# The perceptron's PSUM bank assignment, its semaphore counts, and the order of its layers for the last pairs

A Trainium2 kernel in raw Bass, reviewed for correctness before it was run.

## The reference

~~~python
import numpy as np
import jax
import jax.numpy as jnp
def _softmax(x, axis=-1):
    return jax.nn.softmax(x, axis=axis)
def _gelu(x):
    return jax.nn.gelu(x, approximate=True)
def _silu(x):
    return jax.nn.silu(x)
def _sigmoid(x):
    return jax.nn.sigmoid(x)
def _layernorm(x, axis=-1, eps=1e-05):
    m = jnp.mean(x, axis=axis, keepdims=True)
    v = jnp.var(x, axis=axis, keepdims=True)
    return (x - m) / jnp.sqrt(v + eps)
def _scatter_add(tgt, idx, src, axis=0):
    return tgt.at[idx].add(src)
def _segment_sum(src, seg, n):
    return jax.ops.segment_sum(src, seg, n)
kernel_name = 'mk_dlrm_tower_d1_rec_r8_fe4bda'
def setup_inputs(seed: int=0):
    np.random.seed(seed)
    _w = jnp.asarray
    def _rec_inputs():
        import jax
        import jax.numpy as jnp
        _tk = jax.random.key(seed)
        ids = jnp.stack([jax.random.randint(jax.random.fold_in(_tk, 200 + f), (2048,), 0, v, jnp.int32) for f, v in enumerate([12500, 12500, 1250, 125000, 1000, 1000, 1000, 1250, 1000, 1000, 1000, 1000, 1250, 12500, 1000, 1250, 1000, 1250, 1000, 1000, 12500, 1000, 12500, 1250, 12500, 1250])], axis=1)
        tbl_0 = 0.05 * jax.random.normal(jax.random.fold_in(_tk, 500 + 0), (12500, 128), jnp.float32)
        tbl_1 = 0.05 * jax.random.normal(jax.random.fold_in(_tk, 500 + 1), (12500, 128), jnp.float32)
        tbl_2 = 0.05 * jax.random.normal(jax.random.fold_in(_tk, 500 + 2), (1250, 128), jnp.float32)
        tbl_3 = 0.05 * jax.random.normal(jax.random.fold_in(_tk, 500 + 3), (125000, 128), jnp.float32)
        tbl_4 = 0.05 * jax.random.normal(jax.random.fold_in(_tk, 500 + 4), (1000, 128), jnp.float32)
        tbl_5 = 0.05 * jax.random.normal(jax.random.fold_in(_tk, 500 + 5), (1000, 128), jnp.float32)
        tbl_6 = 0.05 * jax.random.normal(jax.random.fold_in(_tk, 500 + 6), (1000, 128), jnp.float32)
        tbl_7 = 0.05 * jax.random.normal(jax.random.fold_in(_tk, 500 + 7), (1250, 128), jnp.float32)
        tbl_8 = 0.05 * jax.random.normal(jax.random.fold_in(_tk, 500 + 8), (1000, 128), jnp.float32)
        tbl_9 = 0.05 * jax.random.normal(jax.random.fold_in(_tk, 500 + 9), (1000, 128), jnp.float32)
        tbl_10 = 0.05 * jax.random.normal(jax.random.fold_in(_tk, 500 + 10), (1000, 128), jnp.float32)
        tbl_11 = 0.05 * jax.random.normal(jax.random.fold_in(_tk, 500 + 11), (1000, 128), jnp.float32)
        tbl_12 = 0.05 * jax.random.normal(jax.random.fold_in(_tk, 500 + 12), (1250, 128), jnp.float32)
        tbl_13 = 0.05 * jax.random.normal(jax.random.fold_in(_tk, 500 + 13), (12500, 128), jnp.float32)
        tbl_14 = 0.05 * jax.random.normal(jax.random.fold_in(_tk, 500 + 14), (1000, 128), jnp.float32)
        tbl_15 = 0.05 * jax.random.normal(jax.random.fold_in(_tk, 500 + 15), (1250, 128), jnp.float32)
        tbl_16 = 0.05 * jax.random.normal(jax.random.fold_in(_tk, 500 + 16), (1000, 128), jnp.float32)
        tbl_17 = 0.05 * jax.random.normal(jax.random.fold_in(_tk, 500 + 17), (1250, 128), jnp.float32)
        tbl_18 = 0.05 * jax.random.normal(jax.random.fold_in(_tk, 500 + 18), (1000, 128), jnp.float32)
        tbl_19 = 0.05 * jax.random.normal(jax.random.fold_in(_tk, 500 + 19), (1000, 128), jnp.float32)
        tbl_20 = 0.05 * jax.random.normal(jax.random.fold_in(_tk, 500 + 20), (12500, 128), jnp.float32)
        tbl_21 = 0.05 * jax.random.normal(jax.random.fold_in(_tk, 500 + 21), (1000, 128), jnp.float32)
        tbl_22 = 0.05 * jax.random.normal(jax.random.fold_in(_tk, 500 + 22), (12500, 128), jnp.float32)
        tbl_23 = 0.05 * jax.random.normal(jax.random.fold_in(_tk, 500 + 23), (1250, 128), jnp.float32)
        tbl_24 = 0.05 * jax.random.normal(jax.random.fold_in(_tk, 500 + 24), (12500, 128), jnp.float32)
        tbl_25 = 0.05 * jax.random.normal(jax.random.fold_in(_tk, 500 + 25), (1250, 128), jnp.float32)
        _rk = jax.random.fold_in(_tk, 7)
        r_dense_features = 7.22013e-05 + 1.00017 * jax.random.normal(jax.random.fold_in(_rk, 101), (2048, 128), jnp.float32)
        W_top1 = 0.0456912 * jax.random.normal(jax.random.fold_in(_tk, 801), (479, 512), jnp.float32)
        W_top2 = 0.0441942 * jax.random.normal(jax.random.fold_in(_tk, 802), (512, 256), jnp.float32)
        W_top3 = 0.0625 * jax.random.normal(jax.random.fold_in(_tk, 803), (256, 1), jnp.float32)
        b_top1 = jnp.zeros((512,), jnp.float32)
        b_top2 = jnp.zeros((256,), jnp.float32)
        return (r_dense_features, ids, tbl_0, tbl_1, tbl_2, tbl_3, tbl_4, tbl_5, tbl_6, tbl_7, tbl_8, tbl_9, tbl_10, tbl_11, tbl_12, tbl_13, tbl_14, tbl_15, tbl_16, tbl_17, tbl_18, tbl_19, tbl_20, tbl_21, tbl_22, tbl_23, tbl_24, tbl_25, W_top1, b_top1, W_top2, b_top2, W_top3)
    r_dense_features, ids, tbl_0, tbl_1, tbl_2, tbl_3, tbl_4, tbl_5, tbl_6, tbl_7, tbl_8, tbl_9, tbl_10, tbl_11, tbl_12, tbl_13, tbl_14, tbl_15, tbl_16, tbl_17, tbl_18, tbl_19, tbl_20, tbl_21, tbl_22, tbl_23, tbl_24, tbl_25, W_top1, b_top1, W_top2, b_top2, W_top3 = _rec_inputs()
    def _L0_rec_setup():
        import jax, jax.numpy as jnp
        import numpy as np
        FEATURE_NUM = 27
        key = jax.random.key(seed)
        k1, k2 = jax.random.split(key)
        B, N, D = (8192, FEATURE_NUM - 1, 128)
        dense_features = jax.random.normal(k1, (B, D), dtype=jnp.float32)
        sparse_features = jax.random.normal(k2, (B, N, D), dtype=jnp.float32)
        return {'dense_features': dense_features, 'sparse_features': sparse_features}
    _L0_rec_all = _L0_rec_setup()
    _L0_rec_in = {k: v for k, v in _L0_rec_all.items() if k in ()}
    del _L0_rec_all
    return {'r_dense_features': r_dense_features, 'ids': ids, 'tbl_0': tbl_0, 'tbl_1': tbl_1, 'tbl_2': tbl_2, 'tbl_3': tbl_3, 'tbl_4': tbl_4, 'tbl_5': tbl_5, 'tbl_6': tbl_6, 'tbl_7': tbl_7, 'tbl_8': tbl_8, 'tbl_9': tbl_9, 'tbl_10': tbl_10, 'tbl_11': tbl_11, 'tbl_12': tbl_12, 'tbl_13': tbl_13, 'tbl_14': tbl_14, 'tbl_15': tbl_15, 'tbl_16': tbl_16, 'tbl_17': tbl_17, 'tbl_18': tbl_18, 'tbl_19': tbl_19, 'tbl_20': tbl_20, 'tbl_21': tbl_21, 'tbl_22': tbl_22, 'tbl_23': tbl_23, 'tbl_24': tbl_24, 'tbl_25': tbl_25, 'W_top1': W_top1, 'b_top1': b_top1, 'W_top2': W_top2, 'b_top2': b_top2, 'W_top3': W_top3}
def reference(r_dense_features, ids, tbl_0, tbl_1, tbl_2, tbl_3, tbl_4, tbl_5, tbl_6, tbl_7, tbl_8, tbl_9, tbl_10, tbl_11, tbl_12, tbl_13, tbl_14, tbl_15, tbl_16, tbl_17, tbl_18, tbl_19, tbl_20, tbl_21, tbl_22, tbl_23, tbl_24, tbl_25, W_top1, b_top1, W_top2, b_top2, W_top3):
    import jax
    import jax.numpy as jnp
    def _L0_rec_ref(dense_features, sparse_features):
        import jax, jax.numpy as jnp
        import numpy as np
        FEATURE_NUM = 27
        combined = jnp.concatenate([dense_features[:, None, :], sparse_features], axis=1)
        interactions = jnp.einsum('bfd,bgd->bfg', combined, combined)
        iu, ju = jnp.triu_indices(FEATURE_NUM, k=1)
        return interactions[:, iu, ju]
    e = jnp.stack([tbl_0[ids[:, 0]], tbl_1[ids[:, 1]], tbl_2[ids[:, 2]], tbl_3[ids[:, 3]], tbl_4[ids[:, 4]], tbl_5[ids[:, 5]], tbl_6[ids[:, 6]], tbl_7[ids[:, 7]], tbl_8[ids[:, 8]], tbl_9[ids[:, 9]], tbl_10[ids[:, 10]], tbl_11[ids[:, 11]], tbl_12[ids[:, 12]], tbl_13[ids[:, 13]], tbl_14[ids[:, 14]], tbl_15[ids[:, 15]], tbl_16[ids[:, 16]], tbl_17[ids[:, 17]], tbl_18[ids[:, 18]], tbl_19[ids[:, 19]], tbl_20[ids[:, 20]], tbl_21[ids[:, 21]], tbl_22[ids[:, 22]], tbl_23[ids[:, 23]], tbl_24[ids[:, 24]], tbl_25[ids[:, 25]]], axis=1)
    z = _L0_rec_ref(r_dense_features, e)
    z = z.reshape(z.shape[0], -1)
    h = jnp.concatenate([z, r_dense_features], axis=1)
    h = jnp.maximum(h @ W_top1 + b_top1, 0.0)
    h = jnp.maximum(h @ W_top2 + b_top2, 0.0)
    y = h @ W_top3
    return y
_drawn_inputs = setup_inputs
def setup_inputs(seed=0):
    import zlib
    import numpy as np
    out = dict(_drawn_inputs(seed))
    spreads = {'b_top1': (0.0, 0.1), 'b_top2': (0.0, 0.1)}
    factors = {}
    for name, (base, spread) in spreads.items():
        noise = np.random.default_rng([zlib.crc32(name.encode()), seed]).standard_normal(out[name].shape)
        drawn = base * np.exp(spread * noise) if base else spread * noise
        out[name] = jnp.asarray(drawn.astype(out[name].dtype))
    for name, factor in factors.items():
        out[name] = (out[name] * factor).astype(out[name].dtype)
    return out
~~~

## The kernel before

This version passed the check below.

~~~python
from contextlib import ExitStack
import concourse.bass as bass
from concourse import mybir
F32 = mybir.dt.float32
F32R = mybir.dt.float32r
U32 = mybir.dt.uint32
I32 = mybir.dt.int32
ACT = mybir.ActivationFunctionType
ALU = mybir.AluOpType
P = 128
NT = 26
NF = NT + 1
OH = 7
NX = NF - OH
S = 4
Q = P // S
TPP = 2
CW = TPP * P
STEPS = 8
GQ = TPP * Q // STEPS
TG = 4
NTG = -(-NX // TG)
NK = (NF - 1) // 2
ROW = NF - 1
KT = 3
FPK = NF // KT
KP = FPK * NK
PLANES = 2
PIECES = [(0, 0, NF), (1, 0, 2 * NF), (2, 32, 64), (2, 64, 3 * NF), (3, 64, 4 * NF)]
assert all(first >= NF * (s - 1) or s < PLANES for s, first, _ in PIECES)
assert all(first <= NF * s or (s, 32, first) in PIECES for s, first, _ in PIECES)
OH_HALVES = [(0, -(-OH // 2)), (-(-OH // 2), OH)]
assert OH <= STEPS
SCHEDULE = []
for _k in range(STEPS):
    _tl, _part = divmod(_k, STEPS // TPP)
    _turns = [("turn", _tl, j) for j in range(NTG)] if _part == STEPS // TPP - 1 else []
    if _k < OH:
        SCHEDULE.append(("pick", _k))
    if _k == STEPS // TPP + 2:
        SCHEDULE.append(("mlp2",))
    SCHEDULE += _turns[:2] + [("dots", _k)] + _turns[2:]
    if _k == STEPS // TPP + 1:
        SCHEDULE.append(("mlp1",))
SCHEDULE.insert(len(SCHEDULE) - 1, ("mlp3",))
SCHEDULE_0 = [w for w in SCHEDULE if w[0][:3] != "mlp"]
H = STEPS // TPP
DOTS = [("dots", k) for k in range(STEPS)]
PICKS = [("pick", k) for k in range(OH)]
LAST_TURNS = [("turn", TPP - 1, j) for j in range(NTG)]
FIRST_TILE = SCHEDULE[:SCHEDULE.index(("dots", H))]
REST = [w for two in zip(DOTS[H:], PICKS[H + 1:]) for w in two] + DOTS[OH - 1:] + [("mlp1",)]
INFLOW = [w for w in SCHEDULE if w[0] in ("pick", "turn")]
TP = len(INFLOW)
WITH_EXTRA = 1
EXTRA = 2
EXTRA_PICKS = [("pick", OH + k) for k in range(EXTRA)]
def with_extra(works):
    at = works.index(("pick", OH - 1)) + 1
    return works[:at] + EXTRA_PICKS + works[at:]
assert EXTRA % 2 == 0
def extras(v):
    return EXTRA if isinstance(v, int) and v == WITH_EXTRA else 0
def extras_before(v):
    return 0 if isinstance(v, int) and v <= WITH_EXTRA else EXTRA
def inflow(v):
    return with_extra(INFLOW) if extras(v) else INFLOW
def groups_before(v):
    return v * TP + extras_before(v)
def picks_before(v):
    return v * OH + extras_before(v)
def wait_above_zero(eng, sem, count):
    if not isinstance(count, int) or count > 0:
        eng.wait_ge(sem, count)
def dlrm_tower(nc, dense, dense_cols, ids, ids_rows, ids_extra_row, gathered, picked, w1_pairs, w1_dense, b1, w2, b2, w3, z_dram,
               out):
    B, D = dense.shape
    TILES = B // P
    NP = TILES // TPP
    N1 = w1_dense.shape[1]
    N2 = w2.shape[1]
    M1 = N1 // P
    M2 = N2 // P
    MLP = M1 + M2 + 1
    V = picked[0].shape[0]
    VC = 8
    VP = V // VC
    HALF = VC // 2
    assert D == P and V == VP * VC and VP <= P and NF * NK == NF * (NF - 1) // 2
    with ExitStack() as ctx:
        def sb(name, shape, dt=F32):
            return ctx.enter_context(nc.sbuf_tensor(name, shape, dt))
        def psum(name, shape):
            return ctx.enter_context(nc.psum_tensor(name, shape, F32))
        def sem(name):
            return ctx.enter_context(nc.semaphore(name))
        ident = sb("ident", [P, P])
        idx = sb("idx", [P, TPP, NT], U32)
        x = sb("x", [P, TPP, NX, D])
        table_hl = sb("table_hl", [P, OH, VC, 2, D], F32R)
        row_id = sb("row_id", [P, VC])
        ids_b = sb("ids_b", [P, OH, CW], I32)
        onehot = sb("onehot", [P, VC, CW], F32R)
        xt = sb("xt", [P, 2, CW, NF])
        zs = sb("zs", [P, 2, PLANES, NF, TPP, Q])
        zt = sb("zt", [P, KT + 1, CW])
        zt_hl = sb("zt_hl", [P, 2, KT + 1, CW], F32R)
        w1_hl = sb("w1_hl", [P, 2, KT + 1, N1], F32R)
        w2_sb = sb("w2_sb", [P, M1, N2])
        w3_sb = sb("w3_sb", [P, M2])
        b1_sb = sb("b1_sb", [P, M1])
        b2_sb = sb("b2_sb", [P, M2])
        h1 = sb("h1", [P, M1, CW])
        h2 = sb("h2", [P, M2, CW])
        h2w = sb("h2w", [P, CW])
        ones = sb("ones", [P, 1])
        y_sb = sb("y_sb", [1, 2, CW])
        TD = VC * D
        zs_room = [zs[:, i].rearrange("p r g t q -> p (r g t q)") for i in range(2)]
        w1_raw = zs_room[1][:, 0:(KT + 1) * N1].rearrange("p (k n) -> p k n", k=KT + 1)
        xt_room = xt[0:VP, 1].rearrange("p b f -> p (b f)")
        IN_XT = CW * NF // TD
        ids_extra = zs_room[1][:, (KT + 1) * N1:(KT + 1) * N1 + EXTRA * CW].bitcast(I32)\
            .rearrange("p (k n) -> p k n", k=EXTRA)
        assert (OH - IN_XT) * TD <= PLANES * NF * TPP * Q
        assert (KT + 1) * N1 + EXTRA * CW <= PLANES * NF * TPP * Q
        assert EXTRA == 2 and (KT + 1) * CW == TD and M1 * CW == TD and (KT + 1) * N1 == 2 * TD
        raws = [xt_room[:, k * TD:(k + 1) * TD] for k in range(IN_XT)]
        raws += [zs_room[0][0:VP, at:at + TD] for at in range(0, (OH - IN_XT) * TD, TD)]
        raws += [zt[0:VP].rearrange("p k n -> p (k n)"), h1[0:VP].rearrange("p k n -> p (k n)")]
        tables = [table_hl[0:VP, k] for k in range(OH)]
        tables += [room.rearrange("p (c h d) -> p c h d", c=VC, h=2)
                   for room in (zt_hl[0:VP].rearrange("p h k n -> p (h k n)"),
                                w1_hl[0:VP, 0].rearrange("p k n -> p (k n)"))]
        ps_t = psum("ps_t", [P, 2, TG * P])
        ps_g = psum("ps_g", [P, 2, GQ, P])
        ps_m = psum("ps_m", [P, 2, 2 * CW])
        ident_zeroed = sem("ident_zeroed")
        ident_ready = sem("ident_ready")
        ones_ready = sem("ones_ready")
        row_id_ready = sem("row_id_ready")
        raw_loaded = [sem(f"raw_loaded{i}") for i in range(OH + EXTRA)]
        high_ready = sem("high_ready")
        low_ready = sem("low_ready")
        w1_loaded = sem("w1_loaded")
        w1_high_ready = sem("w1_high_ready")
        w1_ready = sem("w1_ready")
        weights_loaded = sem("weights_loaded")
        ids_extra_loaded = sem("ids_extra_loaded")
        ids_b_loaded = [sem(f"ids_b_loaded{i}") for i in range(2)]
        idx_loaded = [sem(f"idx_loaded{i}") for i in range(TPP)]
        dense_loaded = [sem(f"dense_loaded{i}") for i in range(TPP)]
        x_loaded = [sem(f"x_loaded{i}") for i in range(TPP)]
        onehot_made = sem("onehot_made")
        onehot_used = sem("onehot_used")
        tp_ready = sem("tp_ready")
        tp_moved = sem("tp_moved")
        dots_ready = sem("dots_ready")
        dots_moved = [sem(f"dots_moved{i}") for i in range(2)]
        z_stored = sem("z_stored")
        zt_loaded = sem("zt_loaded")
        zt_high_ready = sem("zt_high_ready")
        zt_ready = sem("zt_ready")
        mlp_ready = sem("mlp_ready")
        mlp_moved = sem("mlp_moved")
        h2w_begun = sem("h2w_begun")
        h2w_ready = sem("h2w_ready")
        y_stored = sem("y_stored")
        y_free = sem("y_free")
        Z_DMAS = S + PLANES
        GATHERS = NX - 1
        block = ctx.enter_context(nc.Block())
        @block.sync
        def _(sp):
            def turn_pairs(u):
                half = zs[:, bass.ds(u % 2, 1)].rearrange("p o r g t q -> p (o r) g (t q)")
                for s in range(S):
                    at = NF * s
                    src = half[:, s % PLANES]
                    sp.dma_start(z_dram[0:NF * ROW, s].rearrange("(f g) q -> f g q", f=NF),
                                 src[at:at + NF, 0:ROW]).then_inc(z_stored, 16)
                for plane in range(PLANES):
                    last = z_dram[NF * ROW + 1:NF * ROW + 1 + NK].rearrange("g s q -> s g q")
                    sp.dma_start(last[plane::PLANES],
                                 half[NF * (plane + 1) - 1:NF * S:NF * PLANES, plane, NF - 1 - NK:NF - 1])\
                        .then_inc(z_stored, 16)
            def load_pairs(u):
                for k in range(KT):
                    first = FPK * k * (ROW + 1) + 1
                    rows = z_dram[first:first + FPK * (ROW + 1)].rearrange("(f g) s q -> f g (s q)", f=FPK)
                    sp.dma_start(zt[0:KP, k, :], rows[:, 0:NK]).then_inc(zt_loaded, 16)
            def store_y(u):
                sp.wait_ge(mlp_moved, (u + 1) * MLP)
                sp.nop(nofuse=True)
                sp.dma_start(out[bass.ds(u * CW, CW)].rearrange("(o b) -> o b", o=1),
                             y_sb[:, bass.ds(u % 2, 1)].rearrange("p o n -> p (o n)")).then_inc(y_stored, 16)
                sp.wait_ge(y_stored, (u + 1) * 16)
                sp.nop(nofuse=True)
                sp.sem_inc(y_free, 1)
            def pair(u, first=False):
                for moved in dots_moved:
                    sp.wait_ge(moved, (u + 1) * (STEPS // 2))
                    sp.nop(nofuse=True)
                turn_pairs(u)
                if not first:
                    sp.wait_ge(zt_ready, u)
                    sp.nop(nofuse=True)
                sp.dma_start(zt[:, KT, :], dense_cols[bass.ds(u, 1)].rearrange("o d n -> (o d) n"))\
                    .then_inc(zt_loaded, 16)
                sp.wait_ge(z_stored, (u + 1) * (16 * Z_DMAS))
                sp.nop(nofuse=True)
                load_pairs(u)
                sp.wait_ge(zt_loaded, (u + 1) * (16 * (KT + 1)))
                sp.nop(nofuse=True)
            sp.sem_inc(y_free, 2)
            for k in range(OH + EXTRA):
                sp.dma_start(raws[k], picked[k].rearrange("(p c) d -> p (c d)", c=VC)).then_inc(raw_loaded[k], 16)
            sp.dma_start(w1_raw[0:KP, 0:KT], w1_pairs.rearrange("(k p) n -> p k n", k=KT)).then_inc(w1_loaded, 16)
            sp.dma_start(w1_raw[:, KT], w1_dense).then_inc(w1_loaded, 16)
            sp.dma_start(w2_sb[:], w2.rearrange("(k p) n -> p k n", p=P)).then_inc(weights_loaded, 16)
            with nc.allow_non_contiguous_dma(reason="a few hundred words, once"):
                sp.dma_start(w3_sb[:], w3.rearrange("(k p) o -> p (k o)", p=P)).then_inc(weights_loaded, 16)
                sp.dma_start(b1_sb[:], b1.rearrange("(k p) -> p k", p=P)).then_inc(weights_loaded, 16)
                sp.dma_start(b2_sb[:], b2.rearrange("(k p) -> p k", p=P)).then_inc(weights_loaded, 16)
            sp.wait_ge(low_ready, OH + EXTRA)
            pair(0, first=True)
            with sp.Fori(1, NP - 2) as u:
                pair(u)
                store_y(u - 1)
            for u in (NP - 2, NP - 1):
                pair(u)
            for u in range(NP - 3, NP):
                store_y(u)
        @block.gpsimd
        def _(pool):
            def gather(tl, count=GATHERS):
                for f in range(count):
                    pool.indirect_dma_start(
                        x[:, tl, 1 + f, :], None, gathered[f][1],
                        bass.IndirectOffsetOnAxis(ap=idx[:, tl, gathered[f][0]:gathered[f][0] + 1], axis=0))\
                        .then_inc(x_loaded[tl], 16)
            nc.gpsimd.iota(row_id[:], pattern=[[1, VC]], base=0, channel_multiplier=VC,
                           allow_small_or_imprecise_dtypes=True).then_inc(row_id_ready, 1)
            nc.gpsimd.memset(ident[:], 0.0).then_inc(ident_zeroed, 1)
            nc.gpsimd.memset(ones[:], 1.0).then_inc(ones_ready, 1)
            pool.wait_ge(ident_zeroed, 1)
            nc.gpsimd.affine_select(out=ident[:], in_=ident[:], compare_op=ALU.not_equal, fill=1.0, base=0,
                                    pattern=[[-1, P]], channel_multiplier=1).then_inc(ident_ready, 1)
            for tl in range(TPP):
                pool.wait_ge(idx_loaded[tl], 16)
                gather(tl)
            for tl in range(TPP):
                pool.wait_ge(idx_loaded[tl], 2 * 16)
                pool.wait_ge(tp_ready, INFLOW.index(("turn", tl, NTG - 1)) + 1)
                gather(tl, GATHERS - EXTRA)
            with pool.Fori(WITH_EXTRA + 1, NP) as u:
                for tl in range(TPP):
                    pool.wait_ge(idx_loaded[tl], (u + 1) * 16)
                    pool.nop(nofuse=True)
                    pool.wait_ge(tp_ready, (u - 1) * TP + (EXTRA + INFLOW.index(("turn", tl, NTG - 1)) + 1))
                    pool.nop(nofuse=True)
                    gather(tl)
        @block.tensor
        def _(pe):
            def pick(v, k, at, bank):
                wait_above_zero(pe, tp_moved, groups_before(v) + (at - 1))
                if isinstance(v, int) and v <= WITH_EXTRA:
                    pe.wait_ge(low_ready, k + 1)
                for c in range(VC):
                    if c % HALF == 0:
                        pe.wait_ge(onehot_made, 2 * picks_before(v) + (2 * k + c // HALF + 1))
                    for part in (1, 0):
                        mm = nc.tensor.matmul(ps_t[:, bank, 0:CW], tables[k][:, c, part, :], onehot[0:VP, c, :],
                                              start=(c == 0 and part == 1), stop=(c == VC - 1 and part == 0))
                    if c == HALF - 1:
                        mm.then_inc(onehot_used, 1)
                mm.then_inc(tp_ready, 1)
            def turn(v, tl, j, at, bank):
                if j == 0:
                    pe.wait_ge(dense_loaded[tl], (v + 1) * 16)
                    pe.wait_ge(x_loaded[tl], (v + 1) * (16 * GATHERS) - 16 * extras_before(v + 1))
                wait_above_zero(pe, tp_moved, groups_before(v) + (at - 1))
                fs = range(TG * j, min(TG * (j + 1), NX - extras(v)))
                for f in fs:
                    mm = nc.tensor.transpose(ps_t[:, bank, (f - fs[0]) * P:(f - fs[0] + 1) * P], x[:, tl, f, :],
                                             ident[:])
                mm.then_inc(tp_ready, 1)
            def dots(u, k, parity):
                if k == 0:
                    pe.wait_ge(tp_moved, groups_before(u) + inflow(u).index(("turn", 1, 0)))
                elif k == STEPS // TPP:
                    pe.wait_ge(tp_moved, groups_before(u + 1))
                wait_above_zero(pe, dots_moved[k % 2], u * (STEPS // 2) + k // 2)
                for q in range(GQ):
                    a = (k * GQ + q) * S
                    four = xt[:, parity, a:a + S, :].rearrange("p s f -> p (s f)")
                    mm = nc.tensor.matmul(ps_g[0:S * NF, k % 2, q, 0:S * NF], four, four, start=True, stop=True)
                mm.then_inc(dots_ready, 1)
            def mlp1(u):
                pe.wait_ge(zt_ready, u + 1)
                if isinstance(u, int) and u == 0:
                    pe.wait_ge(w1_ready, 2)
                for m in range(M1):
                    wait_above_zero(pe, mlp_moved, u * MLP + max(m - 1, 0))
                    products = [(k, w, z) for k in range(KT + 1) for w, z in ((1, 0), (0, 1), (0, 0))]
                    for k, w, z in products:
                        n = KP if k < KT else D
                        mm = nc.tensor.matmul(ps_m[:, m % 2, 0:CW], w1_hl[0:n, w, k, m * P:(m + 1) * P],
                                              zt_hl[0:n, z, k, :], start=((k, w, z) == products[0]),
                                              stop=((k, w, z) == products[-1]))
                    mm.then_inc(mlp_ready, 1)
            def mlp2(u):
                pe.wait_ge(mlp_moved, u * MLP + (M1 - 1))
                for m in range(M2):
                    for k in range(M1):
                        if m == 0 and k == M1 - 1:
                            pe.wait_ge(mlp_moved, u * MLP + M1)
                        mm = nc.tensor.matmul(ps_m[:, m % 2, 0:CW], w2_sb[:, k, m * P:(m + 1) * P], h1[:, k, :],
                                              start=(k == 0), stop=(k == M1 - 1))
                    mm.then_inc(mlp_ready, 1)
            def mlp3(u):
                pe.wait_ge(h2w_ready, u + 1)
                mm = nc.tensor.matmul(ps_m[0:1, 0, 0:CW], ones[:], h2w[:], start=True, stop=True)
                mm.then_inc(mlp_ready, 1)
            def run(works, u, parity):
                for work in works:
                    if work[0] in ("pick", "turn"):
                        at = inflow(u + 1).index(work)
                        (pick if work[0] == "pick" else turn)(u + 1, *work[1:], at, ((1 - parity) * TP + at) % 2)
                    elif work[0] == "dots":
                        dots(u, work[1], parity)
                    else:
                        mlp[work[0]](u - 1)
            mlp = {"mlp1": mlp1, "mlp2": mlp2, "mlp3": mlp3}
            pe.wait_ge(ident_ready, 1)
            run(INFLOW, -1, 1)
            pe.wait_ge(ones_ready, 1)
            pe.wait_ge(weights_loaded, 16 * 4)
            run(with_extra(SCHEDULE_0), 0, 0)
            run(SCHEDULE, 1, 1)
            with pe.Fori(1, NP // 2 - 1) as i:
                run(SCHEDULE, 2 * i, 0)
                run(SCHEDULE, 2 * i + 1, 1)
            run(FIRST_TILE + REST, NP - 2, 0)
            run(DOTS[:H - 1], NP - 1, 1)
            run(LAST_TURNS[:2], NP - 2, 0)
            run(DOTS[H - 1:H], NP - 1, 1)
            run(LAST_TURNS[2:], NP - 2, 0)
            run(DOTS[H:], NP - 1, 1)
            run([("mlp2",), ("mlp3",)], NP - 2, 0)
            for u in (NP - 2, NP - 1):
                mlp1(u)
                mlp2(u)
                mlp3(u)
        @block.scalar
        def _(act):
            def load_tile(v, tl):
                t = v * TPP + tl
                act.dma_start(idx[:, tl, :],
                              ids.bitcast(U32).rearrange("(p t) f -> p t f", p=P)[:, bass.ds(t, 1)]
                              .rearrange("p o f -> p (o f)")).then_inc(idx_loaded[tl], 16)
                act.dma_start(x[:, tl, 0, :],
                              dense.rearrange("(p t) d -> p t d", p=P)[:, bass.ds(t, 1)]
                              .rearrange("p o d -> p (o d)")).then_inc(dense_loaded[tl], 16)
            def load_ids_b(v, h):
                ks = slice(*OH_HALVES[h])
                act.dma_start(ids_b[:, ks, :].rearrange("p k n -> p (k n)"),
                              ids_rows[bass.ds(v, 1), ks].rearrange("o k n -> o (k n)")
                              .to_broadcast([P, (ks.stop - ks.start) * CW])).then_inc(ids_b_loaded[h], 16)
            def move_features(v, work, at, bank, parity, more):
                act.wait_ge(tp_ready, groups_before(v) + (at + 1))
                if work[0] == "pick":
                    k = work[1]
                    nc.scalar.copy(xt[:, parity, :, NX + k if k < OH else NX - EXTRA + k - OH], ps_t[:, bank, 0:CW]).then_inc(tp_moved, 1)
                    return
                tl, j = work[1:]
                n = min(TG, NX - extras(v) - TG * j)
                nc.scalar.copy(xt[:, parity, tl * P:(tl + 1) * P, TG * j:TG * j + n],
                               ps_t[:, bank, 0:n * P].rearrange("p (f b) -> p b f", f=n)).then_inc(tp_moved, 1)
                if j == NTG - 1 and more:
                    load_tile(v + 1, tl)
            def move_dots(u, k, parity):
                act.wait_ge(dots_ready, u * STEPS + (k + 1))
                if k == 0:
                    wait_above_zero(act, z_stored, (u - 1) * (16 * Z_DMAS))
                tl, g = divmod(k, STEPS // TPP)
                for s, first, end in PIECES:
                    rows = slice(first, end)
                    last = nc.scalar.copy(zs[rows, parity, s % PLANES, :, tl, g * GQ:(g + 1) * GQ],
                                          ps_g[rows, k % 2, :, s * NF:(s + 1) * NF].rearrange("p q g -> p g q"))
                last.then_inc(dots_moved[0], 1)
            def move_mlp1(u):
                for m in range(M1):
                    act.wait_ge(mlp_ready, u * MLP + (m + 1))
                    nc.scalar.activation(h1[:, m, :], ps_m[:, m % 2, 0:CW], ACT.Relu,
                                         bias=b1_sb[:, m:m + 1]).then_inc(mlp_moved, 1)
            def move_mlp2(u):
                for m in range(M2):
                    act.wait_ge(mlp_ready, u * MLP + (M1 + m + 1))
                    nc.scalar.activation(h2[:, m, :], ps_m[:, m % 2, 0:CW], ACT.Relu,
                                         bias=b2_sb[:, m:m + 1]).then_inc(mlp_moved, 1)
            def move_mlp3(u, parity):
                act.wait_ge(mlp_ready, (u + 1) * MLP)
                act.wait_ge(y_free, u + 1)
                nc.scalar.copy(y_sb[:, parity, :], ps_m[0:1, 0, 0:CW]).then_inc(mlp_moved, 1)
            def run(works, u, parity, more=True):
                for work in works:
                    if work[0] in ("pick", "turn"):
                        at = inflow(u + 1).index(work)
                        if at == 0 and not (isinstance(u, int) and u < 1):
                            for moved in dots_moved:
                                act.wait_ge(moved, u * (STEPS // 2))
                        move_features(u + 1, work, at, ((1 - parity) * TP + at) % 2, 1 - parity, more)
                        for h, (_, end) in enumerate(OH_HALVES):
                            if work == ("pick", end - 1) and more:
                                load_ids_b(u + 2, h)
                    elif work[0] == "dots":
                        if work[1] % 2 == 0:
                            move_dots(u, work[1], parity)
                    elif work[0] == "mlp1":
                        move_mlp1(u - 1)
                    elif work[0] == "mlp2":
                        move_mlp2(u - 1)
                    else:
                        move_mlp3(u - 1, 1 - parity)
            for tl in range(TPP):
                load_tile(0, tl)
            for h in range(2):
                load_ids_b(0, h)
            act.dma_start(ids_extra.rearrange("p k n -> p (k n)"),
                          ids_extra_row.rearrange("(o k) n -> o (k n)", o=1)
                          .to_broadcast([P, EXTRA * CW])).then_inc(ids_extra_loaded, 16)
            def round_tables(ks):
                for k in ks:
                    act.wait_ge(raw_loaded[k], 16)
                    nc.scalar.copy(tables[k][:, :, 0, :], raws[k].rearrange("p (c d) -> p c d", c=VC))\
                        .then_inc(high_ready, 1)
            round_tables(range(OH))
            run(INFLOW[:-NTG], -1, 1)
            round_tables(range(OH, OH + EXTRA))
            run(INFLOW[-NTG:], -1, 1)
            act.wait_ge(low_ready, OH + EXTRA)
            act.wait_ge(weights_loaded, 16 * 4)
            works = with_extra(SCHEDULE_0)
            at = works.index(EXTRA_PICKS[-1]) + 1
            run(works[:at], 0, 0)
            act.wait_ge(w1_loaded, 32)
            nc.scalar.copy(w1_hl[0:KP, 0, 0:KT, :], w1_raw[0:KP, 0:KT, :]).then_inc(w1_high_ready, 1)
            nc.scalar.copy(w1_hl[:, 0, KT, :], w1_raw[:, KT, :]).then_inc(w1_high_ready, 1)
            run(works[at:], 0, 0)
            act.wait_ge(w1_ready, 2)
            run(SCHEDULE, 1, 1)
            with act.Fori(1, NP // 2 - 1) as i:
                run(SCHEDULE, 2 * i, 0)
                run(SCHEDULE, 2 * i + 1, 1)
            run(FIRST_TILE + REST, NP - 2, 0, more=False)
            run(DOTS[:H - 1], NP - 1, 1)
            run(LAST_TURNS[:2], NP - 2, 0, more=False)
            run(DOTS[H - 1:H], NP - 1, 1)
            run(LAST_TURNS[2:], NP - 2, 0, more=False)
            run(DOTS[H:], NP - 1, 1)
            run([("mlp2",), ("mlp3",)], NP - 2, 0, more=False)
            for u, parity in ((NP - 2, 0), (NP - 1, 1)):
                move_mlp1(u)
                move_mlp2(u)
                move_mlp3(u, parity)
        @block.vector
        def _(dve):
            def make_onehot(v, k):
                for h, (first, _) in enumerate(OH_HALVES):
                    if k == first:
                        dve.wait_ge(ids_b_loaded[h], (v + 1) * 16)
                if k == OH:
                    dve.wait_ge(ids_extra_loaded, 16)
                ids_k = ids_b[0:VP, k, :] if k < OH else ids_extra[0:VP, k - OH, :]
                for c in range(VC):
                    if c == 0:
                        wait_above_zero(dve, onehot_used, picks_before(v) + k)
                    elif c == HALF:
                        if k > 0:
                            wait_above_zero(dve, tp_ready, groups_before(v) + (inflow(v).index(("pick", k - 1)) + 1))
                        elif not (isinstance(v, int) and v == 0):
                            dve.wait_ge(tp_ready, groups_before(v) - NTG)
                    last = nc.vector.tensor_scalar(onehot[0:VP, c, :], ids_k,
                                                   row_id[0:VP, c:c + 1], None, ALU.is_equal)
                    if c % HALF == HALF - 1:
                        last.then_inc(onehot_made, 1)
            def move_dots(u, k, parity):
                dve.wait_ge(dots_ready, u * STEPS + (k + 1))
                if k == 1:
                    wait_above_zero(dve, z_stored, (u - 1) * (16 * Z_DMAS))
                tl, g = divmod(k, STEPS // TPP)
                for s, first, end in PIECES:
                    rows = slice(first, end)
                    last = nc.vector.tensor_copy(zs[rows, parity, s % PLANES, :, tl, g * GQ:(g + 1) * GQ],
                                                 ps_g[rows, k % 2, :, s * NF:(s + 1) * NF]
                                                 .rearrange("p q g -> p g q"))
                last.then_inc(dots_moved[1], 1)
            def split(k):
                dve.wait_ge(high_ready, k + 1)
                nc.vector.tensor_tensor(out=tables[k][:, :, 1, :],
                                        in0=raws[k].rearrange("p (c d) -> p c d", c=VC),
                                        in1=tables[k][:, :, 0, :].bitcast(F32),
                                        op=ALU.subtract).then_inc(low_ready, 1)
            def split_zt(u):
                dve.wait_ge(zt_loaded, (u + 1) * (16 * (KT + 1)))
                wait_above_zero(dve, mlp_ready, (u - 1) * MLP + M1)
                nc.vector.tensor_copy(zt_hl[0:KP, 0, 0:KT, :], zt[0:KP, 0:KT, :]).then_inc(zt_high_ready, 1)
                nc.vector.tensor_copy(zt_hl[:, 0, KT, :], zt[:, KT, :]).then_inc(zt_high_ready, 1)
                dve.wait_ge(zt_high_ready, (u + 1) * 2)
                nc.vector.tensor_tensor(out=zt_hl[0:KP, 1, 0:KT, :], in0=zt[0:KP, 0:KT, :],
                                        in1=zt_hl[0:KP, 0, 0:KT, :].bitcast(F32), op=ALU.subtract)
                nc.vector.tensor_tensor(out=zt_hl[:, 1, KT, :], in0=zt[:, KT, :],
                                        in1=zt_hl[:, 0, KT, :].bitcast(F32), op=ALU.subtract).then_inc(zt_ready, 1)
            def weigh_h2(u):
                dve.wait_ge(mlp_moved, u * MLP + (M1 + 1))
                nc.vector.tensor_scalar(h2w[:], h2[:, 0, :], w3_sb[:, 0:1], None, ALU.mult).then_inc(h2w_begun, 1)
                dve.wait_ge(h2w_begun, u + 1)
                dve.wait_ge(mlp_moved, u * MLP + (M1 + M2))
                nc.vector.scalar_tensor_tensor(out=h2w[:], in0=h2[:, 1, :], scalar=w3_sb[:, 1:2], in1=h2w[:],
                                               op0=ALU.mult, op1=ALU.add).then_inc(h2w_ready, 1)
            def pair(u, parity, perceptron=True, ks=range(STEPS)):
                for k in ks:
                    if k + 1 < OH + extras(u + 1):
                        make_onehot(u + 1, k + 1)
                    if k == OH - 1 and not extras(u + 1):
                        make_onehot(u + 2, 0)
                    if k == STEPS // TPP and perceptron:
                        split_zt(u - 1)
                    if k == STEPS - 1 and perceptron:
                        weigh_h2(u - 1)
                    if k % 2 == 1:
                        move_dots(u, k, parity)
            dve.wait_ge(row_id_ready, 1)
            for k in range(OH):
                split(k)
                make_onehot(0, k)
            for k in range(OH, OH + EXTRA):
                split(k)
            dve.wait_ge(low_ready, OH + EXTRA)
            dve.wait_ge(weights_loaded, 16 * 4)
            make_onehot(1, 0)
            pair(0, 0, perceptron=False, ks=range(STEPS - 1))
            make_onehot(1, STEPS)
            make_onehot(2, 0)
            dve.wait_ge(w1_high_ready, 1)
            nc.vector.tensor_tensor(out=w1_hl[0:KP, 1, 0:KT, :], in0=w1_raw[0:KP, 0:KT, :],
                                    in1=w1_hl[0:KP, 0, 0:KT, :].bitcast(F32), op=ALU.subtract).then_inc(w1_ready, 1)
            dve.wait_ge(w1_high_ready, 2)
            nc.vector.tensor_tensor(out=w1_hl[:, 1, KT, :], in0=w1_raw[:, KT, :],
                                    in1=w1_hl[:, 0, KT, :].bitcast(F32), op=ALU.subtract).then_inc(w1_ready, 1)
            move_dots(0, STEPS - 1, 0)
            dve.wait_ge(w1_ready, 2)
            pair(1, 1)
            with dve.Fori(1, NP // 2 - 1) as i:
                pair(2 * i, 0)
                pair(2 * i + 1, 1)
            pair(NP - 2, 0, ks=range(H))
            split_zt(NP - 3)
            make_onehot(NP - 1, H + 1)
            for k in range(H + 1, STEPS, 2):
                if k + 1 < OH:
                    make_onehot(NP - 1, k + 1)
                move_dots(NP - 2, k, 0)
            for k in range(1, STEPS, 2):
                move_dots(NP - 1, k, 1)
            split_zt(NP - 2)
            weigh_h2(NP - 3)
            split_zt(NP - 1)
            weigh_h2(NP - 2)
            weigh_h2(NP - 1)
def kernel(**inputs):
    import numpy as _np
    import concourse.bacc as _bacc
    from concourse import mybir as _mybir
    from concourse.bass_utils import run_bass_kernel_spmd as _run
    nc = _bacc.Bacc("TRN2", target_bir_lowering=False, num_devices=1, dynamic_dma_scratch_size=8192)
    ids = _np.asarray(inputs["ids"])
    dense = _np.asarray(inputs["r_dense_features"])
    w1 = _np.asarray(inputs["W_top1"])
    B = ids.shape[0]
    tiles = B // P
    pairs = tiles // TPP
    rows = [inputs[f"tbl_{f}"].shape[0] for f in range(NT)]
    smallest = [f for f in range(NT) if rows[f] == min(rows)]
    picked = smallest[-OH:]
    extra = smallest[-OH - EXTRA:-OH]
    gathered = [f for f in range(NT) if f not in picked + extra] + extra
    feature = [0] + [1 + t for t in gathered + picked]
    row = {}
    for i in range(NF):
        for j in range(i + 1, NF):
            row[i, j] = row[j, i] = len(row) // 2
    pair_of = [(f, f + k) if f + k < ROW else (f + 1, f + k - ROW) for f in range(NF - 1) for k in range(1, NK + 1)]
    pair_of += [(NF - 1, k) for k in range(NF - 1 - NK, NF - 1)]
    order = _np.array([row[feature[f], feature[g]] for f, g in pair_of])
    given = {f"tbl_{f}": _np.asarray(inputs[f"tbl_{f}"]) for f in range(NT)}
    given.update({name: _np.asarray(inputs[name]) for name in ["b_top1", "W_top2", "b_top2", "W_top3"]})
    given["dense"] = dense
    given["ids"] = ids
    given["w1_pairs"] = w1[order]
    given["w1_dense"] = w1[len(row) // 2:]
    given["dense_cols"] = dense.reshape(Q, S, pairs, TPP, -1).transpose(2, 4, 1, 3, 0).reshape(pairs, -1, CW)
    given["ids_rows"] = ids[:, picked].reshape(P, pairs, TPP, OH).transpose(1, 3, 2, 0).reshape(pairs, OH, CW)
    given["ids_extra_row"] = ids[:, extra].reshape(P, pairs, TPP, EXTRA)[:, WITH_EXTRA].transpose(2, 1, 0)\
        .reshape(EXTRA, CW)
    arrays, a = {}, {}
    for name, value in given.items():
        value = _np.ascontiguousarray(value)
        arrays[f"in_{name}"] = value
        a[name] = nc.dram_tensor(f"in_{name}", value.shape, _mybir.dt.from_np(value.dtype), kind="ExternalInput").ap()
    z = nc.dram_tensor("z_scratch", (NF * (ROW + 1) + 1, S, TPP * Q), _mybir.dt.float32, kind="Internal").ap()
    out = nc.dram_tensor("out_y", (B,), _mybir.dt.float32, kind="ExternalOutput").ap()
    dlrm_tower(nc, a["dense"], a["dense_cols"], a["ids"], a["ids_rows"], a["ids_extra_row"], [(t, a[f"tbl_{t}"]) for t in gathered],
               [a[f"tbl_{t}"] for t in picked + extra], a["w1_pairs"], a["w1_dense"], a["b_top1"], a["W_top2"],
               a["b_top2"], a["W_top3"], z, out)
    r = _run(nc, [arrays], core_ids=[0])
    y = r.results[0]["out_y"].reshape(pairs, S, TPP, Q)
    return _np.ascontiguousarray(y.transpose(3, 1, 0, 2)).reshape(B, 1)
~~~

## The change

The perceptron's matmul groups are numbered by one running index, and each group uses PSUM bank `index % 2`. A group therefore waits only for the group two before it to be moved out. The helpers `mlp_place`, `mlp_before` and `mlp_bank` derive every wait and bank from that index. In the tail, the last layer of a pair is issued after the first layer of the next pair, so TensorE has work while VectorE weighs `h2`.

~~~diff
--- before.py
+++ after.py
@@ -167,8 +167,18 @@
         h2w_ready = sem("h2w_ready")
         y_stored = sem("y_stored")
         y_free = sem("y_free")
         Z_DMAS = S + PLANES
+        def mlp_place(u, layer):
+            if layer == 1:
+                return -1 if isinstance(u, int) and u >= NP - 2 else 0
+            if layer == 2:
+                return M1
+            return MLP - 1 + M1 if isinstance(u, int) and NP - 3 <= u < NP - 1 else M1 + M2
+        def mlp_before(u, layer):
+            return u * MLP + mlp_place(u, layer)
+        def mlp_bank(u, parity, layer, m):
+            return ps_m[:, (parity * MLP + mlp_place(u, layer) + m) % 2, 0:CW]
         GATHERS = NX - 1
         block = ctx.enter_context(nc.Block())
         @block.sync
         def _(sp):
@@ -189,9 +199,9 @@
                     first = FPK * k * (ROW + 1) + 1
                     rows = z_dram[first:first + FPK * (ROW + 1)].rearrange("(f g) s q -> f g (s q)", f=FPK)
                     sp.dma_start(zt[0:KP, k, :], rows[:, 0:NK]).then_inc(zt_loaded, 16)
             def store_y(u):
-                sp.wait_ge(mlp_moved, (u + 1) * MLP)
+                sp.wait_ge(mlp_moved, mlp_before(u, 3) + 1)
                 sp.nop(nofuse=True)
                 sp.dma_start(out[bass.ds(u * CW, CW)].rearrange("(o b) -> o b", o=1),
                              y_sb[:, bass.ds(u % 2, 1)].rearrange("p o n -> p (o n)")).then_inc(y_stored, 16)
                 sp.wait_ge(y_stored, (u + 1) * 16)
@@ -295,33 +305,34 @@
                     a = (k * GQ + q) * S
                     four = xt[:, parity, a:a + S, :].rearrange("p s f -> p (s f)")
                     mm = nc.tensor.matmul(ps_g[0:S * NF, k % 2, q, 0:S * NF], four, four, start=True, stop=True)
                 mm.then_inc(dots_ready, 1)
-            def mlp1(u):
+            def mlp1(u, parity):
                 pe.wait_ge(zt_ready, u + 1)
                 if isinstance(u, int) and u == 0:
                     pe.wait_ge(w1_ready, 2)
                 for m in range(M1):
-                    wait_above_zero(pe, mlp_moved, u * MLP + max(m - 1, 0))
+                    wait_above_zero(pe, mlp_moved, mlp_before(u, 1) + (m - 1))
                     products = [(k, w, z) for k in range(KT + 1) for w, z in ((1, 0), (0, 1), (0, 0))]
                     for k, w, z in products:
                         n = KP if k < KT else D
-                        mm = nc.tensor.matmul(ps_m[:, m % 2, 0:CW], w1_hl[0:n, w, k, m * P:(m + 1) * P],
+                        mm = nc.tensor.matmul(mlp_bank(u, parity, 1, m), w1_hl[0:n, w, k, m * P:(m + 1) * P],
                                               zt_hl[0:n, z, k, :], start=((k, w, z) == products[0]),
                                               stop=((k, w, z) == products[-1]))
                     mm.then_inc(mlp_ready, 1)
-            def mlp2(u):
-                pe.wait_ge(mlp_moved, u * MLP + (M1 - 1))
+            def mlp2(u, parity):
                 for m in range(M2):
+                    pe.wait_ge(mlp_moved, mlp_before(u, 2) + (m - 1))
                     for k in range(M1):
                         if m == 0 and k == M1 - 1:
-                            pe.wait_ge(mlp_moved, u * MLP + M1)
-                        mm = nc.tensor.matmul(ps_m[:, m % 2, 0:CW], w2_sb[:, k, m * P:(m + 1) * P], h1[:, k, :],
+                            pe.wait_ge(mlp_moved, mlp_before(u, 1) + M1)
+                        mm = nc.tensor.matmul(mlp_bank(u, parity, 2, m), w2_sb[:, k, m * P:(m + 1) * P], h1[:, k, :],
                                               start=(k == 0), stop=(k == M1 - 1))
                     mm.then_inc(mlp_ready, 1)
-            def mlp3(u):
+            def mlp3(u, parity):
                 pe.wait_ge(h2w_ready, u + 1)
-                mm = nc.tensor.matmul(ps_m[0:1, 0, 0:CW], ones[:], h2w[:], start=True, stop=True)
+                pe.wait_ge(mlp_moved, mlp_before(u, 3) - 1)
+                mm = nc.tensor.matmul(mlp_bank(u, parity, 3, 0)[0:1], ones[:], h2w[:], start=True, stop=True)
                 mm.then_inc(mlp_ready, 1)
             def run(works, u, parity):
                 for work in works:
                     if work[0] in ("pick", "turn"):
@@ -329,9 +340,9 @@
                         (pick if work[0] == "pick" else turn)(u + 1, *work[1:], at, ((1 - parity) * TP + at) % 2)
                     elif work[0] == "dots":
                         dots(u, work[1], parity)
                     else:
-                        mlp[work[0]](u - 1)
+                        mlp[work[0]](u - 1, 1 - parity)
             mlp = {"mlp1": mlp1, "mlp2": mlp2, "mlp3": mlp3}
             pe.wait_ge(ident_ready, 1)
             run(INFLOW, -1, 1)
             pe.wait_ge(ones_ready, 1)
@@ -346,13 +357,14 @@
             run(LAST_TURNS[:2], NP - 2, 0)
             run(DOTS[H - 1:H], NP - 1, 1)
             run(LAST_TURNS[2:], NP - 2, 0)
             run(DOTS[H:], NP - 1, 1)
-            run([("mlp2",), ("mlp3",)], NP - 2, 0)
-            for u in (NP - 2, NP - 1):
-                mlp1(u)
-                mlp2(u)
-                mlp3(u)
+            mlp2(NP - 3, 1)
+            for u, parity in ((NP - 2, 0), (NP - 1, 1)):
+                mlp1(u, parity)
+                mlp3(u - 1, 1 - parity)
+                mlp2(u, parity)
+            mlp3(NP - 1, 1)
         @block.scalar
         def _(act):
             def load_tile(v, tl):
                 t = v * TPP + tl
@@ -388,22 +400,22 @@
                     rows = slice(first, end)
                     last = nc.scalar.copy(zs[rows, parity, s % PLANES, :, tl, g * GQ:(g + 1) * GQ],
                                           ps_g[rows, k % 2, :, s * NF:(s + 1) * NF].rearrange("p q g -> p g q"))
                 last.then_inc(dots_moved[0], 1)
-            def move_mlp1(u):
+            def move_mlp1(u, parity):
                 for m in range(M1):
-                    act.wait_ge(mlp_ready, u * MLP + (m + 1))
-                    nc.scalar.activation(h1[:, m, :], ps_m[:, m % 2, 0:CW], ACT.Relu,
+                    act.wait_ge(mlp_ready, mlp_before(u, 1) + (m + 1))
+                    nc.scalar.activation(h1[:, m, :], mlp_bank(u, parity, 1, m), ACT.Relu,
                                          bias=b1_sb[:, m:m + 1]).then_inc(mlp_moved, 1)
-            def move_mlp2(u):
+            def move_mlp2(u, parity):
                 for m in range(M2):
-                    act.wait_ge(mlp_ready, u * MLP + (M1 + m + 1))
-                    nc.scalar.activation(h2[:, m, :], ps_m[:, m % 2, 0:CW], ACT.Relu,
+                    act.wait_ge(mlp_ready, mlp_before(u, 2) + (m + 1))
+                    nc.scalar.activation(h2[:, m, :], mlp_bank(u, parity, 2, m), ACT.Relu,
                                          bias=b2_sb[:, m:m + 1]).then_inc(mlp_moved, 1)
             def move_mlp3(u, parity):
-                act.wait_ge(mlp_ready, (u + 1) * MLP)
+                act.wait_ge(mlp_ready, mlp_before(u, 3) + 1)
                 act.wait_ge(y_free, u + 1)
-                nc.scalar.copy(y_sb[:, parity, :], ps_m[0:1, 0, 0:CW]).then_inc(mlp_moved, 1)
+                nc.scalar.copy(y_sb[:, parity, :], mlp_bank(u, parity, 3, 0)[0:1]).then_inc(mlp_moved, 1)
             def run(works, u, parity, more=True):
                 for work in works:
                     if work[0] in ("pick", "turn"):
                         at = inflow(u + 1).index(work)
@@ -417,11 +429,11 @@
                     elif work[0] == "dots":
                         if work[1] % 2 == 0:
                             move_dots(u, work[1], parity)
                     elif work[0] == "mlp1":
-                        move_mlp1(u - 1)
+                        move_mlp1(u - 1, 1 - parity)
                     elif work[0] == "mlp2":
-                        move_mlp2(u - 1)
+                        move_mlp2(u - 1, 1 - parity)
                     else:
                         move_mlp3(u - 1, 1 - parity)
             for tl in range(TPP):
                 load_tile(0, tl)
@@ -458,13 +470,14 @@
             run(LAST_TURNS[:2], NP - 2, 0, more=False)
             run(DOTS[H - 1:H], NP - 1, 1)
             run(LAST_TURNS[2:], NP - 2, 0, more=False)
             run(DOTS[H:], NP - 1, 1)
-            run([("mlp2",), ("mlp3",)], NP - 2, 0, more=False)
+            move_mlp2(NP - 3, 1)
             for u, parity in ((NP - 2, 0), (NP - 1, 1)):
-                move_mlp1(u)
-                move_mlp2(u)
-                move_mlp3(u, parity)
+                move_mlp1(u, parity)
+                move_mlp3(u - 1, 1 - parity)
+                move_mlp2(u, parity)
+            move_mlp3(NP - 1, 1)
         @block.vector
         def _(dve):
             def make_onehot(v, k):
                 for h, (first, _) in enumerate(OH_HALVES):
@@ -503,21 +516,21 @@
                                         in1=tables[k][:, :, 0, :].bitcast(F32),
                                         op=ALU.subtract).then_inc(low_ready, 1)
             def split_zt(u):
                 dve.wait_ge(zt_loaded, (u + 1) * (16 * (KT + 1)))
-                wait_above_zero(dve, mlp_ready, (u - 1) * MLP + M1)
+                wait_above_zero(dve, mlp_ready, mlp_before(u - 1, 1) + M1)
                 nc.vector.tensor_copy(zt_hl[0:KP, 0, 0:KT, :], zt[0:KP, 0:KT, :]).then_inc(zt_high_ready, 1)
                 nc.vector.tensor_copy(zt_hl[:, 0, KT, :], zt[:, KT, :]).then_inc(zt_high_ready, 1)
                 dve.wait_ge(zt_high_ready, (u + 1) * 2)
                 nc.vector.tensor_tensor(out=zt_hl[0:KP, 1, 0:KT, :], in0=zt[0:KP, 0:KT, :],
                                         in1=zt_hl[0:KP, 0, 0:KT, :].bitcast(F32), op=ALU.subtract)
                 nc.vector.tensor_tensor(out=zt_hl[:, 1, KT, :], in0=zt[:, KT, :],
                                         in1=zt_hl[:, 0, KT, :].bitcast(F32), op=ALU.subtract).then_inc(zt_ready, 1)
             def weigh_h2(u):
-                dve.wait_ge(mlp_moved, u * MLP + (M1 + 1))
+                dve.wait_ge(mlp_moved, mlp_before(u, 2) + 1)
                 nc.vector.tensor_scalar(h2w[:], h2[:, 0, :], w3_sb[:, 0:1], None, ALU.mult).then_inc(h2w_begun, 1)
                 dve.wait_ge(h2w_begun, u + 1)
-                dve.wait_ge(mlp_moved, u * MLP + (M1 + M2))
+                dve.wait_ge(mlp_moved, mlp_before(u, 2) + M2)
                 nc.vector.scalar_tensor_tensor(out=h2w[:], in0=h2[:, 1, :], scalar=w3_sb[:, 1:2], in1=h2w[:],
                                                op0=ALU.mult, op1=ALU.add).then_inc(h2w_ready, 1)
             def pair(u, parity, perceptron=True, ks=range(STEPS)):
                 for k in ks:
~~~

## The check

The check is the build for the chip, then a run in the instruction-level simulator with its race detector on. The run must end, and the outputs must be finite and agree with the reference within bounds. The ways it can end:

A. it passes
B. a data race: two accesses to the same memory (SBUF, PSUM or DRAM) that nothing orders, a PSUM bank conflict among them
C. a semaphore race: a wait that different increments can meet, or an increment or clear that is not ordered with a wait and can change what the wait sees
D. deadlock or hang: instructions wait on each other for ever, whether the build finds the cycle, the simulator stops, or the run times out
E. NaN or inf turns up in an output or on the way
F. wrong values: finite, but they differ from the reference by more than the check allows
G. a read of memory that was never written or still holds another tile's data, or an access out of bounds
H. the build refuses the kernel: no space, an operand or instruction that the hardware rules do not allow, or a check of the builder such as low-precision accumulation
I. the chip stops the program with an error

## The review, before the run

Sizes: B=2048 gives NP=8, M1=4, M2=2, MLP=7. The Python-level `run` calls and the loops `Fori(1, 3)` cover pairs 0 to 4 in the regular order. After those come mlp1(5) at the end of `REST`, and then the new tail.

**Running index against the helpers.** This is the place that deserves the least trust. TensorE's real order from pair 5 on is:
- mlp1(5) 35–38, mlp2(5) 39–40
- mlp1(6) 41–44, mlp3(5) 45, mlp2(6) 46–47
- mlp1(7) 48–51, mlp3(6) 52, mlp2(7) 53–54, mlp3(7) 55

The helpers agree:
- Layer 1 has place -1 for u≥6, giving 42-1=41 and 49-1=48.
- Layer 2 has place 4, giving 39, 46 and 53.
- Layer 3 has place 10 for u=5 and 6, giving 45 and 52. It is 6 for u=7, giving 55.

Loop values are not Python ints, so they take the regular places; they only reach pairs 0 to 4. ScalarE lists its moves in the same order, so `mlp_ready` and `mlp_moved` count the same groups.

**Banks.** `parity * MLP + place + m` has the parity of the running index, because 7u and 7·parity agree mod 2. At u=6, layer 1, m=0 it is -1 % 2 = 1, and 41 is odd. mlp3(5) gives 17, odd like 45. mlp3(6) gives 10, even like 52. Every call passes the true parity of its pair, including `mlp3(u - 1, 1 - parity)`. Writer and reader share the helper.

**PSUM reuse.** Group n waits for `mlp_moved` ≥ n-1, so group n-2, the bank's last user, has been read out. This holds in `mlp_before(u, 1) + (m - 1)`, `mlp_before(u, 2) + (m - 1)` and `mlp_before(u, 3) - 1`. For u=0 the counts -1 and 0 are skipped, and both banks are fresh. Each group starts with `start=True` in a bank with no other open group.

**h1.** For regular pairs mlp2 first waits for 7u+3, which covers the three blocks read by k=0..2, and then for 7u+4 before k=3. For u=6 it waits for 45, all of mlp1(6). A rewrite by `move_mlp1(6)` waits for `mlp_ready` 42, after mlp2(5) at 39–40.

**h2.** `move_mlp2(6)` waits for `mlp_ready` 47. TensorE issued mlp3(5) before that group, behind `h2w_ready` ≥ 6, so `weigh_h2(5)` has finished reading. Pair 7 works the same way through index 52.

**h2w.** `weigh_h2(6)` waits for `mlp_moved` 47, which includes mlp3(5) at 45. `weigh_h2(7)` waits for 54, past 52.

**zt_hl.** `split_zt(7)` waits for `mlp_ready` 45, the end of mlp1(6). `split_zt(6)` waits for 39, the end of mlp1(5). At u=0 the count is -3 and is skipped.

**y_sb.** `store_y` waits for 46, 53 and 56 for pairs 5, 6 and 7, each just past its mlp3. `y_free` stands at 7 after SP's loop. mlp3(5) needs 6, mlp3(6) needs 7, and mlp3(7) needs 8 from `store_y(5)`, which needs only 46.

**Deadlock.** VectorE's tail order is split_zt(6), weigh_h2(5), split_zt(7), weigh_h2(6), weigh_h2(7).
- weigh_h2(5) needs mlp2(5) moved, which waits on nothing later.
- split_zt(7) needs mlp1(6), which TensorE now issues before mlp3(5).
- mlp3(6) needs weigh_h2(6), which needs mlp2(6) moved, index 47.
- SP finishes pair(7) before `store_y(5)`. pair(7) needs `zt_ready` 7 from split_zt(6), so no cycle closes.

In the main loop mlp1's first wait is looser by one, and its second equals the old first. The added mlp3 wait is already implied by `h2w_ready`.

**Build.** `mlp_bank(...)[0:1]` slices the partition dimension of an access pattern, as `src[at:at + NF, 0:ROW]` already did. Bank indices are Python ints. Consecutive waits already occur in `turn`. PSUM stays at 2+4+2 banks.

**Numerics.** Operands, products and accumulation order are unchanged.

Chances: A 93%, B 2%, C 1%, D 1.5%, E 0.3%, F 1%, G 0.4%, H 0.7%, I 0.1%.

Forecast: A

## The result

The version passed the check.

## Why

The pass fits one account: the helpers give each perceptron group its true place in the order in which TensorE and ScalarE both handle the groups. With NP = 8, M1 = 4 and MLP = 7, pairs 0 to 4 keep the order mlp1, mlp2, mlp3. From pair 5 on, the groups are:
- mlp1(5) 35–38 and mlp2(5) 39–40
- mlp1(6) 41–44, mlp3(5) 45 and mlp2(6) 46–47
- mlp1(7) 48–51, mlp3(6) 52, mlp2(7) 53–54 and mlp3(7) 55

**The exceptions.** `return -1 if isinstance(u, int) and u >= NP - 2 else 0` gives 41 and 48. `MLP - 1 + M1` gives 45 and 52. A loop value is not a Python int, but the loops never reach the moved pairs.

Suppose the -1 were missing (not run). In code order, TensorE issues mlp1(6) m=0 and comes to its wait for m=1, which would ask `mlp_moved` for 42. ScalarE comes to its move of m=0, which would ask `mlp_ready` for 43. The counts would stand at 41 and 42, so each engine would wait for the other for ever.

**Banks.** `(parity * MLP + mlp_place(u, layer) + m) % 2` equals the running index mod 2, because 7u and 7·parity agree mod 2. `ps_m` is `[P, 2, 2 * CW]`, so each half is 512 fp32 values, one 2 KiB bank. A group that waits for `mlp_moved` ≥ n-1 knows that group n-2, the last user of its bank, has been read.

**The new wait in mlp3.** For regular pairs, `pe.wait_ge(mlp_moved, mlp_before(u, 3) - 1)` is already implied by `h2w_ready`. For mlp3(5) it does real work. `weigh_h2(5)` guarantees only 41 moves, and mlp1(6) m=3 had waited for 43. Group 45 uses bank 1, last used by group 43, whose move makes the count 44. Without this wait, the matmul could write while ScalarE still reads (not run).

**Layer 3's place.** If pair 5 had kept place 6, its bank would still be right, since 6 and 10 are both even. ScalarE would then ask `mlp_ready` for only 42, which is already met after mlp1(6). It could read the bank before the mlp3(5) matmul (not run).

**Position in the tail.** `mlp3(u - 1, 1 - parity)` stands before `mlp2(u, parity)`. mlp3(5) waits for `h2w_ready` 6, so `weigh_h2(5)` has finished reading `h2` before TensorE issues group 46. `move_mlp2(6)` overwrites `h2` only at `mlp_ready` 47. With the two calls swapped on both engines and the places adjusted, nothing would hold that overwrite back (not run).

**Other reused buffers.**
- `h2w`: `weigh_h2(6)` waits for 47 moves and `weigh_h2(7)` for 54, each past the earlier mlp3 at 45 and 52.
- `zt_hl`: `mlp_before(u - 1, 1) + M1` gives 39 and 45 for pairs 6 and 7, the ends of mlp1(5) and mlp1(6).
- `y_sb`: `y_free` reaches 7 in SP's loop. mlp3(7) needs 8, which `store_y(5)` supplies after 46 moves.

The evidence is two passes, before and after. It does not show which single waits are needed, and the failures described above come from reading the code. No time was given, so whether the new order runs faster is not settled.

## On a chip

A simulator pass does not show the time gained or how engine overlap falls on silicon; no chip run is shown. The Trainium skill's page "PSUM — Partial Sum Buffer" says that a clash on one bank and quadrant is an error on the chip and that an increment attached to the producing instruction fires on its completion. The perceptron's matmul groups and moves attach their increments that way, for example `mm.then_inc(mlp_ready, 1)`.

## The review in hindsight

The forecast was right. The deciding step was to write out TensorE's real group order from 35 to 55 and compare every helper value with it: "Layer 1 has place -1 for u≥6, giving 42-1=41 and 49-1=48". One list then settled the banks, the counts on both semaphores and the buffer reuse in the tail. The check of `h2`, which rests on TensorE issuing mlp3(5) before group 46, closed a dependency that no semaphore on ScalarE states directly.

One place was thin. The review says of the main loop that the added mlp3 wait "is already implied by `h2w_ready`", and covers the tail only through the general n-1 rule. In the tail that wait is needed for mlp3(5): `h2w_ready` guarantees 41 moves, while the bank needs 44. The conclusion was unaffected.

## What to carry to other kernels

When a change reorders the groups that share a counting semaphore, list the real order on the producing and the consuming engine with absolute numbers, and compare every wait and bank choice with that list. Check the special cases for the last trips separately, since a bank formula mod 2 can stay right while the wait count beside it is wrong. A wait that is redundant in the steady loop may be the only guard in a reordered tail, and a buffer may be protected only by a chain of waits that runs through the issue order on another engine.
